# A change to a kernel

A Trainium2 kernel in raw Bass. Each change is traced through the code before it is run; then its result is given, and at the end why.

## The inputs

From the reference program:

~~~python
kernel_name = 'mk_prb_d1_jaxref_r8_cb12b9'
~~~

The reference program's inputs, by name, type and shape:

~~~text
L0_attn_x: float32 [2, 1024, 128]
L0_attn_wq: float32 [128, 1024]
L0_attn_wk_down: float32 [128, 64]
L0_attn_wv_down: float32 [128, 64]
L0_attn_wk_up: float32 [32, 128]
L0_attn_wv_up: float32 [32, 128]
L0_attn_wo: float32 [1024, 128]
L0_ffn_Wqkv: float32 [6, 128, 3072]
L0_ffn_q_scale: float32 [6, 64]
L0_ffn_k_scale: float32 [6, 64]
L0_ffn_Wo: float32 [6, 1024, 128]
L0_ffn_ln_g: float32 [6, 128]
L0_ffn_ln_b: float32 [6, 128]
L0_ffn_W1: float32 [6, 128, 682]
L0_ffn_b1: float32 [6, 682]
L0_ffn_W2: float32 [6, 341, 128]
L0_ffn_b2: float32 [6, 128]
~~~

## The kernel

This version passes the check below. Parts that the changes do not touch are left out, as marked.

~~~python
from contextlib import ExitStack
import numpy as np
import concourse.bass as bass
from concourse import mybir
F32 = mybir.dt.float32
ALU = mybir.AluOpType
ACT = mybir.ActivationFunctionType
AXX = mybir.AxisListType.X
P = 128
B, T, D = 2, 1024, 128
NT = T // P
TILES = B * NT
GH, KV, GD, LAT = 8, 2, 128, 32
REP = GH // KV
G_SCALE = float(GD) ** -0.5
DEPTH, LH, LD, WIN = 6, 16, 64, 32
HALF = LD // 2
NG = LH // 4
NP = LH // 2
NW = P // WIN
QK_SCALE = 8.0
FF = int(D * 4 * 2 / 3)
FJ = [(0, 128), (128, 128), (256, FF - 256)]
CH = 512
NC = B * T // CH
CR = 8
NEG = -1.0e30
C_ID, C_MEAN, C_CAUS, C_SEL, C_ONE, C_CAP, C_HALF = 0, 128, 256, 384, 896, 928, 928 + 64 * NT
C_N = C_HALF + 1
(V_QA, V_QB, V_KA, V_KB, V_NKA, V_NKB, V_G, V_B, V_B1A, V_B1G, V_B2) = 0, 1, 2, 3, 4, 5, 6, 7, 8, 11, 14
V_N = 15
def shape_constants():
    c = np.zeros((P, C_N), np.float32)
    i = np.arange(P)
    c[:, C_ID:C_ID + P] = np.eye(P)
    c[:, C_MEAN:C_MEAN + P] = 1.0 / D
    c[:, C_CAUS:C_CAUS + P] = np.where(i[None, :] <= i[:, None], 3.0e38, NEG)
    for g in range(NG):
        s = np.zeros((P, P), np.float32)
        s[32 * g + i // 32, i] = 1.0
        c[:, C_SEL + P * g:C_SEL + P * (g + 1)] = s
    c[i, C_ONE + i // 32] = 1.0
    r, k = i[:, None] % WIN, np.arange(2 * WIN)[None, :]
    inside = (k >= r) & (k <= r + WIN)
    for n in range(NT):
        ok = inside & ((i[:, None] >= WIN) | (k >= WIN)) if n == 0 else inside
        c[:, C_CAP + 64 * n:C_CAP + 64 * (n + 1)] = np.where(ok, 3.0e38, NEG)
    c[:, C_HALF] = -0.5
    f = np.float32
    half = np.arange(0, LD, 2, dtype=f)
    inv_freq = f(1.0) / np.power(f(10000.0), half / f(LD))
    t = np.arange(T, dtype=f)
    freqs = t[:, None] * inv_freq[None, :]
    base = (half + f(0.4 * LD)) / f(1.4 * LD)
    power = (t - f(T // 2)) / f(WIN // 2)
    scale = np.power(base[None, :], power[:, None])
    cos, sin = np.cos(freqs), np.sin(freqs)
    tabs = [cos * scale, sin * scale, cos / scale, sin / scale]
    tabs = np.stack([np.tile(x.T, (4, 1)) for x in tabs]).astype(f)
    return c, np.ascontiguousarray(tabs)
def build(nc, x, wq, wkd, wvd, wku, wvuT, wo, wqkv, lwo, w1, w2, par, cst_d, tab_d, out):
    ctx = ExitStack()
    with ctx:
        def sb(name, shape):
            return ctx.enter_context(nc.sbuf_tensor(name, shape, F32))
        def sem(name):
            return ctx.enter_context(nc.semaphore(name))
        cst = sb("cst", [P, C_N])
# ... lines 69 to 72 left out
        W2 = sb("W2", [P, 3, D])
        tabs = sb("tabs", [P, 2, 2, 2, T])
        ident = cst[:, C_ID:C_ID + P]
        meanw = cst[:, C_MEAN:C_MEAN + P]
        caus = cst[:, C_CAUS:C_CAUS + P]
        ones4 = cst[:, C_ONE:C_ONE + 32]
        def sel(g):
            return cst[:, C_SEL + P * g:C_SEL + P * (g + 1)]
        X = sb("X", [P, B, T + 1])
        X1 = sb("X1", [P, B, T + 1])
        res = sb("res", [P, TILES, D])
# ... lines 84 to 92 left out
        sq = sb("sq", [P, 2, CH])
        swp = sb("swp", [P, 2, CH])
        ssc = sb("ssc", [P, 2 * P])
        inv = sb("inv", [P, 2 * P])
        rq8 = sb("rq8", [P, 2, LH])
        prob = sb("prob", [P, 2, LH * 64])
        nmax = sb("nmax", [P, LH])
# ... lines 100 to 103 left out
        fs = sb("fs", [P, CH])
        xc = sb("xc", [P, CH])
        fsq = sb("fsq", [P, CH])
        rstd = sb("rstd", [P, CH])
        xn = sb("xn", [P, CH])
        gl = [ptile[:, 0:4, :].rearrange("p a b -> p (a b)"),
              ptile[:, 4:8, :].rearrange("p a b -> p (a b)"),
# ... lines 111 to 130 left out
        banks = ctx.enter_context(nc.psum_tensor("banks", [P, 8 * 512], F32))
        def bk(i):
            return banks[:, 512 * i:512 * i + 512]
        def two(i):
            return banks[:, 512 * i:512 * i + 1024]
        scores_ps = two(3).rearrange("p (h k) -> p h k", h=LH)
        outputs_ps = two(5).rearrange("p (h d) -> p h d", h=LH)
        counted = {
            "pe": ("ln_xT wvo_mm lq_mm lk_mm lkk_mm lvl_mm ls_mm lt_mm ly_mm lo_mm v_mm u_mm ss_mm rqT_mm "
                   "rkb_mm s_mm pt_mm pv_mm ot_mm wo_mm f_mu f_var f_a f_g f_out_mm fin_mm").split(),
            "act": ("xs_cp x_init wvo_cp lx_cp lq_cp lkl_cp lvl_cp ls_exp lt_cp ly_cp v_cp u_sq s_exp pt_cp ot_cp "
                   "f_sq f_gl").split(),
            "dve": ("lo_add st_bn st_ag st_eps ln_x ls_cap ls_max ls_neg ls_rec ls_nrm u_c u_s ss_cl rqT_cp k_nrm s_rq "
                   "s_cap s_max s_sub s_sum s_inv o_nrm wo_add tab_sc f_cp f_xc f_eps f_xn f_aff f_h x_new "
                   "fin_add").split(),
            "pool": ("st_pow zeroed u_rot ss_inv f_pow").split(),
        }
        s = {n: sem(n) for v in counted.values() for n in v}
        def credit(eng, name):
            for n in counted[name]:
                eng.sem_inc(s[n], CR)
        c_in, w_in, ffw_in, qkvw_in, tab_in = (sem(n) for n in ("c_in", "w_in", "ffw_in", "qkvw_in", "tab_in"))
# ... lines 153 to 155 left out
        def slots(eng, layer, slot):
            slot(layer, 0, 0, True, False, False)
            slot(layer, 0, 1, True, True, False)
            with eng.Fori(1, TILES // 2) as k:
                slot(layer, k, 0, True, True, True)
                slot(layer, k, 1, True, True, True)
            slot(layer, TILES // 2, 0, False, True, True)
            slot(layer, TILES // 2, 1, False, False, True)
        def column(n):
            return n * P + n // NT
# ... lines 166 to 168 left out
        def groups(i):
            return (i + 4) // 4
        def done_groups(j):
            return sum(groups(bodies[k][0]) for k in range(j))
        NTR = done_groups(len(bodies))
        @block.sync
        def _(sp):
            for q in kd_in + vd_in:
                sp.sem_inc(q, CR)
            sp.dma_start(cst[:, :], cst_d).then_inc(c_in, 16)
            sp.dma_start(res[:, :, :], x.rearrange("b (t p) d -> p (b t) d", p=P)).then_inc(xl_in, 16)
            sp.dma_start(gwo, wo.rearrange("(h p) n -> p h n", p=P)).then_inc(lat_w, 16)
            sp.dma_start(gwku, wku).then_inc(lat_w, 16)
            sp.dma_start(gwvu, wvuT).then_inc(lat_w, 16)
            with sp.Fori(0, B * KV) as it:
                kv = sp.snap(it % KV)
                sp.wait_ge(s["lvl_mm"], CR + it)
                sp.dma_start(gwq, wq[bass.ds(kv, 1), :, :].rearrange("a p n -> p (a n)")).then_inc(lat_wq, 16)
                sp.dma_start(gwk, wkd[bass.ds(kv, 1), :, :].rearrange("a p n -> p (a n)")).then_inc(lat_wq, 16)
                sp.dma_start(gwv, wvd[bass.ds(kv, 1), :, :].rearrange("a p n -> p (a n)")).then_inc(lat_wq, 16)
            def load_attention(layer):
                sp.dma_start(Wqkv[:, :], wqkv[bass.ds(layer, 1), :, :].rearrange("a p n -> p (a n)")).then_inc(qkvw_in, 16)
                sp.dma_start(Wo[:, :, :], lwo[bass.ds(layer, 1), :, :].rearrange("a (k p) n -> p (a k) n", p=P)).then_inc(qkvw_in, 16)
                for kind in range(2):
                    for fn in range(2):
                        for hf in range(2):
                            sp.dma_start(tabs[:, kind, fn, hf, :], tab_d[2 * kind + fn, :, :]).then_inc(tab_in, 16)
            sp.wait_ge(s["zeroed"], CR + 7)
            load_attention(0)
            with sp.Fori(0, DEPTH) as layer:
                sp.wait_ge(s["x_new"], CR + layer * NC + NC)
                sp.dma_start(parv[:, :], par[bass.ds(layer, 1), :, :].rearrange("a p n -> p (a n)")).then_inc(w_in, 16)
                sp.dma_start(W1[:, :], w1[bass.ds(layer, 1), :, :].rearrange("a p n -> p (a n)")).then_inc(ffw_in, 16)
                sp.dma_start(W2[:, :, :], w2[bass.ds(layer, 1), :, :, :].rearrange("a p k n -> p (a k) n")).then_inc(ffw_in, 16)
                def slot(layer, k, par_, a, b, c):
                    n = k * 2 + par_
                    G, GK = layer * TILES + n, layer * (TILES // 2) + k
                    if a:
                        sp.wait_ge(s["pv_mm"], CR + G - 1)
                        sp.wait_ge(s["v_cp"], CR + G * 2 + 2)
                        for o in range(2):
                            r = 64 * o
                            src = vs[:, par_, 512 * o:512 * (o + 1)]
                            prev = vs[:, 1 - par_, 512 * o:512 * (o + 1)]
                            for w in range(NW):
                                sp.dma_start(vd[par_][r + 32:r + 64, w, o, :], src[32 * w:32 * w + 32, :]).then_inc(vd_in[par_], 16)
                                before = src[32 * w - 32:32 * w, :] if w else prev[96:128, :]
                                sp.dma_start(vd[par_][r:r + 32, w, o, :], before).then_inc(vd_in[par_], 16)
                        sp.wait_ge(s["k_nrm"], CR + G * 2 + 2)
                        for h in range(4):
                            sp.dma_start(kd[par_][32 * h:32 * h + 32, :, h, :], kr[32 * h:32 * h + 32, :, :]).then_inc(kd_in[par_], 16)
                slots(sp, layer, slot)
                following = sp.snap((layer + 1) % DEPTH)
                sp.wait_ge(s["wo_mm"], CR + layer * TILES + TILES)
                sp.wait_ge(s["u_s"], CR + (layer + 1) * TILES * 4)
                load_attention(following)
            sp.wait_ge(qkvw_in, 32 * (DEPTH + 1))
            sp.wait_ge(tab_in, 128 * (DEPTH + 1))
            for g4 in range(TILES // 4):
                sp.wait_ge(s["fin_add"], CR + g4 + 1)
                sp.dma_start(out.rearrange("b (t p) d -> p (b t) d", p=P)[:, 4 * g4:4 * g4 + 4, :],
                             res[:, 4 * g4:4 * g4 + 4, :]).then_inc(out_in, 16)
            sp.wait_ge(out_in, 16 * (TILES // 4))
        @block.gpsimd
        def _(pool):
            credit(pool, "pool")
            pool.memset(X[:, :, 0:1], 0.0).then_inc(s["zeroed"], 1)
            pool.memset(X1[:, :, 0:1], 0.0).then_inc(s["zeroed"], 1)
            pool.memset(vs[:, 1, :], 0.0).then_inc(s["zeroed"], 1)
            pool.wait_ge(c_in, 16)
            pool.wait_ge(s["st_eps"], CR + 1)
            pool.tensor_tensor(rstd[:, 0:TILES], rstd[:, 32:32 + TILES],
                               cst[:, C_HALF:C_HALF + 1].to_broadcast([P, TILES]), ALU.pow).then_inc(s["st_pow"], 1)
            pool.wait_ge(s["lo_add"], CR + B * KV * NT)
            pool.wait_ge(lat_wq, 16 * 3 * B * KV)
            pool.wait_ge(s["lq_mm"], CR + B * KV * 8)
            for i in range(4):
                pool.memset(arena[:, 4096 * i:4096 * (i + 1)], 0.0).then_inc(s["zeroed"], 1)
            with pool.Fori(0, DEPTH) as layer:
                def slot(layer, k, par_, a, b, c):
                    n = k * 2 + par_
                    G, GK = layer * TILES + n, layer * (TILES // 2) + k
                    if not a:
                        return
                    for u in range(4):
                        pool.wait_ge(s["u_s"], CR + G * 4 + u + 1)
                        if u < 2:
                            dst = qr[:, par_, 4 * u:4 * u + 4, :]
                        else:
                            dst = kr[:, 4 * (u - 2):4 * (u - 2) + 4, :]
                        pool.tensor_tensor(dst, dst, swp[:, u % 2, :].rearrange("p (j t) -> p j t", j=4),
                                           ALU.add).then_inc(s["u_rot"], 1)
                    pool.wait_ge(s["ss_cl"], CR + G + 1)
                    pool.tensor_tensor(inv[:, :], ssc[:, :], cst[:, C_HALF:C_HALF + 1].to_broadcast([P, 2 * P]),
                                       ALU.pow).then_inc(s["ss_inv"], 1)
                slots(pool, layer, slot)
                for c in range(NC):
                    F = layer * NC + c
                    pool.wait_ge(s["f_eps"], CR + F + 1)
                    pool.tensor_tensor(rstd[:, :], rstd[:, :], cst[:, C_HALF:C_HALF + 1].to_broadcast([P, CH]),
                                       ALU.pow).then_inc(s["f_pow"], 1)
        @block.scalar
        def _(act):
            credit(act, "act")
            for g4 in range(TILES // 4):
                act.wait_ge(s["ln_xT"], CR + g4 + 1)
                b, t0 = divmod(4 * g4, NT)
                ins = act.activation(X[:, b, 1 + P * t0:1 + P * (t0 + 4)], bk(g4 % 2), ACT.Copy)
# ... lines 277 to 279 left out
            with act.Fori(0, B * KV) as it:
# ... lines 281 to 295 left out
                def exps(j):
                    J = it * len(bodies) + j
                    n = (bodies[j][0] + 1) * P
                    act.wait_ge(s["ls_neg"], CR + J + 1)
                    act.wait_ge(s["lt_mm"], CR + it * NTR + (done_groups(j - 1) if j >= 2 else 0))
                    act.activation(gp[:, j % 2, 0:n], two(2 * (j % 2))[:, 0:n], ACT.Exp, bias=gst[:, 8 + j % 2:9 + j % 2],
                                   scale=G_SCALE, accum_out=gst[:, 12 + j % 2:13 + j % 2]).then_inc(s["ls_exp"], 1)
                def evacuate(j):
                    i, h = bodies[j]
                    if h == 0:
                        act.wait_ge(s["ly_mm"], CR + it * NT + i)
                    for g in range(groups(i)):
                        k = done_groups(j) + g
                        act.wait_ge(s["lt_mm"], CR + it * NTR + k + 1)
                        nb = min(4, i + 1 - 4 * g)
                        act.activation(gpt[:, h, 4 * g:4 * g + nb, :],
                                       bk(4 + k % 2)[:, 0:P * nb].rearrange("p (k t) -> p k t", k=nb), ACT.Copy)\
                           .then_inc(s["lt_cp"], 1)
                    if h == REP - 1:
                        act.wait_ge(s["ly_mm"], CR + it * NT + i + 1)
                        act.wait_ge(s["lo_mm"], CR + it * NT + i)
                        act.activation(gy, bk(6)[:, 256:256 + P], ACT.Copy).then_inc(s["ly_cp"], 1)
                exps(0)
                for j in range(len(bodies)):
                    if j + 1 < len(bodies):
                        exps(j + 1)
                    evacuate(j)
            def shift(layer, n, par_):
                act.wait_ge(s["x_new"], CR + layer * NC + n // 4 + 1)
                act.wait_ge(s["u_mm"], CR + (layer * TILES + n) * 4 - 4)
                act.activation(xs[0:64, par_, :], Xf[0:64, bass.ds(column(n) + 1, P)], ACT.Copy).then_inc(s["xs_cp"], 1)
                act.activation(xs[64:128, par_, :], Xf[64:128, bass.ds(column(n), P)], ACT.Copy).then_inc(s["xs_cp"], 1)
            with act.Fori(0, DEPTH) as layer:
                def slot(layer, k, par_, a, b, c):
                    n = k * 2 + par_
                    G, GK = layer * TILES + n, layer * (TILES // 2) + k
# ... lines 332 to 347 left out
                    if b:
                        act.wait_ge(s["s_sub"], CR + G)
                        act.activation(prob[:, 1 - par_, :], prob[:, 1 - par_, :], ACT.Exp).then_inc(s["s_exp"], 1)
                    if c:
                        for i in range(2):
                            act.wait_ge(s["ot_mm"], CR + (G - 2) * 2 + i + 1)
                            act.activation(otile[:, 4 * i:4 * i + 4, :], bk(7 - 2 * i).rearrange("p (k t) -> p k t", k=4),
                                           ACT.Copy).then_inc(s["ot_cp"], 1)
                def square(G, u):
                    act.wait_ge(s["u_mm"], CR + G * 4 + u + 1)
                    act.wait_ge(s["ss_mm"], CR + G * 4 + u - 1)
                    act.activation(sq[:, u % 2, :], bk(u % 2), ACT.Square).then_inc(s["u_sq"], 1)
                slots(act, layer, slot)
                def ln_square(c):
                    F = layer * NC + c
                    act.wait_ge(s["f_xc"], CR + F + 1)
                    act.wait_ge(s["f_var"], CR + F)
                    act.activation(fsq[:, :], xc[:, :], ACT.Square).then_inc(s["f_sq"], 1)
                ln_square(0)
                for c in range(NC):
                    F = layer * NC + c
                    if c + 1 < NC:
                        ln_square(c + 1)
                    for j, (_, m) in enumerate(FJ):
                        act.wait_ge(s["f_g"], CR + F * 3 + j + 1)
                        act.wait_ge(s["f_h"], CR + F * 3 + j - 2)
                        act.activation(gl[j][0:m, :], bk(3 + j % 2)[0:m, :], ACT.Gelu,
                                       bias=parv[0:m, V_B1G + j:V_B1G + j + 1]).then_inc(s["f_gl"], 1)
        @block.vector
        def _(dve):
            credit(dve, "dve")
            dve.wait_ge(xl_in, 16)
            st6 = fsq[:, 0:6 * TILES].rearrange("p (t k) -> p t k", k=6)
            ag = fs[:, 0:2 * TILES].rearrange("p (t k) -> p t k", k=2)
            for t in range(TILES):
                dve.bn_stats(st6[:, t, :], res[:, t, :]).then_inc(s["st_bn"], 1)
            for t in range(TILES):
                dve.wait_ge(s["st_bn"], CR + t + 1)
                dve.bn_aggr(ag[:, t, :], st6[:, t, :]).then_inc(s["st_ag"], 1)
            dve.wait_ge(s["st_ag"], CR + TILES)
            dve.tensor_scalar(rstd[:, 32:32 + TILES], ag[:, :, 1], 1e-5, None, ALU.add).then_inc(s["st_eps"], 1)
            dve.wait_ge(s["st_pow"], CR + 1)
            xln = prob[:, :, :].rearrange("p a (t d) -> p (a t) d", d=D)
            for t in range(TILES):
                dve.tensor_scalar(xln[:, t, :], res[:, t, :], ag[:, t, 0:1], rstd[:, t:t + 1], ALU.subtract, ALU.mult)\
                   .then_inc(s["ln_x"], 1)
            dve.wait_ge(s["x_init"], CR + TILES // 4)
            dve.sem_inc(s["x_new"], NC)
            def add_out(it, i):
                tile = (it // KV) * NT + i
                r = res[:, bass.ds(tile, 1), :].rearrange("p a d -> p (a d)")
                dve.wait_ge(s["lo_mm"], CR + it * NT + i + 1)
                dve.tensor_tensor(r, bk(7)[:, 0:D], r, ALU.add).then_inc(s["lo_add"], 1)
            with dve.Fori(0, B * KV) as it:
                def peak(j):
                    i, h = bodies[j]
                    J = it * len(bodies) + j
                    n = (i + 1) * P
                    S = two(2 * (j % 2))
                    dve.wait_ge(s["ls_mm"], CR + J + 1)
                    dve.tensor_tensor(S[:, i * P:n], S[:, i * P:n], caus, ALU.min).then_inc(s["ls_cap"], 1)
                    dve.wait_ge(s["ls_cap"], CR + J + 1)
                    dve.reduce_max(gst[:, 4 + j % 2:5 + j % 2], S[:, 0:n], AXX).then_inc(s["ls_max"], 1)
                    dve.wait_ge(s["ls_max"], CR + J + 1)
                    dve.tensor_scalar(gst[:, 8 + j % 2:9 + j % 2], gst[:, 4 + j % 2:5 + j % 2], -G_SCALE, None, ALU.mult)\
                       .then_inc(s["ls_neg"], 1)
                def normalise(j):
                    J = it * len(bodies) + j
                    n = (bodies[j][0] + 1) * P
                    dve.wait_ge(s["ls_exp"], CR + J + 1)
                    dve.reciprocal(gst[:, 16 + j % 2:17 + j % 2], gst[:, 12 + j % 2:13 + j % 2]).then_inc(s["ls_rec"], 1)
                    dve.wait_ge(s["ls_rec"], CR + J + 1)
                    dve.tensor_scalar(gp[:, j % 2, 0:n], gp[:, j % 2, 0:n], gst[:, 16 + j % 2:17 + j % 2], None, ALU.mult)\
                       .then_inc(s["ls_nrm"], 1)
# ... lines 422 to 430 left out
            with dve.Fori(0, DEPTH) as layer:
                dve.wait_ge(w_in, layer * 16 + 16)
                dve.wait_ge(tab_in, layer * 128 + 128)
                dve.tensor_scalar(parv[:, V_NKA:V_NKA + 1], parv[:, V_QB:V_QB + 1], -1.0, None, ALU.mult).then_inc(s["tab_sc"], 1)
                dve.tensor_scalar(parv[:, V_NKB:V_NKB + 1], parv[:, V_KB:V_KB + 1], -1.0, None, ALU.mult).then_inc(s["tab_sc"], 1)
# ... lines 436 to 463 left out
                def slot(layer, k, par_, a, b, c):
                    n = k * 2 + par_
                    G, GK = layer * TILES + n, layer * (TILES // 2) + k
# ... lines 467 to 481 left out
                    if b:
                        cap = cst[:, bass.ds(((n - 1) % NT) * 64 + C_CAP, 64)]
                        dve.wait_ge(s["s_rq"], CR + G)
                        dve.tensor_tensor(sm3, sm3, cap.rearrange("p (o k) -> p o k", o=1).to_broadcast([P, LH, 64]),
                                          ALU.min).then_inc(s["s_cap"], 1)
                        dve.wait_ge(s["s_cap"], CR + G)
                        dve.reduce_max(nmax[:, :], sm3, AXX).then_inc(s["s_max"], 1)
                        dve.wait_ge(s["s_max"], CR + G)
                        dve.tensor_tensor(sm3, sm3, nmax[:, :].rearrange("p (h o) -> p h o", o=1).to_broadcast([P, LH, 64]),
                                          ALU.subtract).then_inc(s["s_sub"], 1)
                    if a:
                        dve.wait_ge(s["ss_mm"], CR + G * 4 + 4)
                        dve.tensor_scalar(ssc[:, :], bk(2)[:, 0:2 * P], 1e-24, None, ALU.max).then_inc(s["ss_cl"], 1)
                    if c:
                        dve.wait_ge(s["pv_mm"], CR + G - 1)
                        dve.wait_ge(s["s_inv"], CR + G - 1)
                        dve.tensor_tensor(osb[:, :, :], outputs_ps,
                                          den[:, par_, :].rearrange("p (h o) -> p h o", o=1).to_broadcast([P, LH, LD]),
                                          ALU.mult).then_inc(s["o_nrm"], 1)
                    if a:
                        dve.wait_ge(s["rqT_mm"], CR + G + 1)
                        dve.tensor_scalar(rq8[:, par_, :].rearrange("p (g h) -> p g h", g=NG),
                                          bk(2)[:, 0:P].rearrange("p (g h) -> p g h", g=NG)[:, :, 0:4], QK_SCALE, None,
                                          ALU.mult).then_inc(s["rqT_cp"], 1)
                    if b:
                        dve.wait_ge(s["s_exp"], CR + G)
                        dve.reduce_sum(den[:, 1 - par_, :], sm3, AXX).then_inc(s["s_sum"], 1)
                        dve.wait_ge(s["s_sum"], CR + G)
                        dve.reciprocal(den[:, 1 - par_, :], den[:, 1 - par_, :]).then_inc(s["s_inv"], 1)
                    if a:
                        dve.wait_ge(s["rkb_mm"], CR + G + 1)
# ... lines 513 to 524 left out
                def shifted(c):
                    F = layer * NC + c
                    b, t0 = divmod(c * CH, T)
                    dve.wait_ge(s["wo_add"], CR + layer * TILES + TILES)
                    dve.tensor_copy(fs[0:64, :], X1[0:64, b, 1 + t0:1 + t0 + CH]).then_inc(s["f_cp"], 1)
                    dve.tensor_copy(fs[64:128, :], X1[64:128, b, t0:t0 + CH]).then_inc(s["f_cp"], 1)
                    dve.wait_ge(s["f_mu"], CR + F + 1)
                    dve.wait_ge(s["f_cp"], CR + F * 2 + 2)
                    dve.tensor_tensor(xc[:, :], bk(2), fs[:, :], ALU.subtract).then_inc(s["f_xc"], 1)
                def variance(c):
                    F = layer * NC + c
                    dve.wait_ge(s["f_var"], CR + F + 1)
                    dve.tensor_scalar(rstd[:, :], bk(2), 1e-5, None, ALU.add).then_inc(s["f_eps"], 1)
                def affine(c):
                    F = layer * NC + c
                    dve.wait_ge(s["f_pow"], CR + F + 1)
                    dve.scalar_tensor_tensor(xn[:, :], xc[:, :], -1.0, rstd[:, :], ALU.mult, ALU.mult).then_inc(s["f_xn"], 1)
                    dve.wait_ge(s["f_xn"], CR + F + 1)
                    dve.tensor_scalar(xn[:, :], xn[:, :], parv[:, V_G:V_G + 1], parv[:, V_B:V_B + 1], ALU.mult, ALU.add)\
                       .then_inc(s["f_aff"], 1)
                def gated(c, j):
                    F = layer * NC + c
                    m = FJ[j][1]
                    dve.wait_ge(s["f_a"], CR + F * 3 + j + 1)
                    dve.wait_ge(s["f_gl"], CR + F * 3 + j + 1)
                    dve.wait_ge(s["f_out_mm"], CR + F)
                    dve.scalar_tensor_tensor(hb[j][0:m, :], bk(j % 2)[0:m, :], parv[0:m, V_B1A + j:V_B1A + j + 1],
                                             gl[j][0:m, :], ALU.add, ALU.mult).then_inc(s["f_h"], 1)
# ... lines 553 to 555 left out
                for c in range(NC):
                    F = layer * NC + c
# ... lines 558 to 577 left out
        def _(pe):
            credit(pe, "pe")
            def mm(o, l, r, start=True, stop=True):
                return pe.matmul(o, l, r, start=start, stop=stop)
# ... lines 582 to 619 left out
                def scores(j):
                    i, h = bodies[j]
                    n = (i + 1) * P
                    if j >= 2:
                        pe.wait_ge(s["ls_exp"], CR + it * len(bodies) + j - 1)
                    for k in range(0, n, 512):
                        w = min(512, n - k)
                        ins = mm(two(2 * (j % 2))[:, k:k + w], gq[:, h, P * i:P * i + P], gk[:, k:k + w])
                    ins.then_inc(s["ls_mm"], 1)
# ... lines 629 to 640 left out
                        pe.wait_ge(s["lt_cp"], CR + it * NTR + done_groups(j + 1))
# ... lines 642 to 648 left out
                def project(i):
                    pe.wait_ge(s["ly_cp"], CR + it * NT + i + 1)
                    pe.wait_ge(s["lo_add"], CR + it * NT + i)
                    mm(bk(7)[:, 0:D], gy, gvo[:, bass.ds(it % KV, 1), :].rearrange("p a n -> p (a n)")).then_inc(s["lo_mm"], 1)
# ... lines 653 to 663 left out
            with pe.Fori(0, DEPTH) as layer:
                def unit(G, par_, u):
                    if u < 2:
                        pe.wait_ge(s["v_cp"], CR + G * 2 + 1 + u)
                    else:
                        pe.wait_ge(s["u_s"], CR + G * 4 + u - 1)
                    for j in range(4):
                        w = Wqkv[:, (4 * u + j) * P:(4 * u + j + 1) * P]
                        ins = mm(bk(u % 2)[:, P * j:P * j + P], w, xs[:, par_, :])
                    ins.then_inc(s["u_mm"], 1)
                def square_sums(G, u):
                    if u == 0:
                        pe.wait_ge(s["k_nrm"], CR + G * 2)
                    pe.wait_ge(s["u_sq"], CR + G * 4 + u + 1)
                    for gg in range(2):
                        g = 2 * (u % 2) + gg
                        for a_ in range(2):
                            ins = mm(bk(2)[32 * g:32 * g + 32, P * (u // 2):P * (u // 2) + P], ones4,
                                     sq[:, u % 2, P * (2 * gg + a_):P * (2 * gg + a_ + 1)], a_ == 0, a_ == 1)
                    ins.then_inc(s["ss_mm"], 1)
                def slot(layer, k, par_, a, b, c):
                    n = k * 2 + par_
                    G, GK = layer * TILES + n, layer * (TILES // 2) + k
# ... lines 687 to 741 left out
                    if c:
                        pe.wait_ge(s["o_nrm"], CR + G - 1)
                        for i in range(2):
                            for k in range(4):
                                pr = 4 * i + k
                                ins = pe.transpose(bk(7 - 2 * i)[:, P * k:P * k + P],
                                                   osb[:, 2 * pr:2 * pr + 2, :].rearrange("p a d -> p (a d)"), ident)
                            ins.then_inc(s["ot_mm"], 1)
                    if a:
                        pe.wait_ge(s["ss_inv"], CR + G + 1)
                        pe.transpose(bk(2)[:, 0:P], inv[:, 0:P], ident).then_inc(s["rqT_mm"], 1)
                    if c:
                        pe.wait_ge(s["ot_cp"], CR + (G - 1) * 2)
                        for k in range(NP):
                            ins = mm(bk(6)[:, 0:P], Wo[:, k, :], otile[:, k, :], k == 0, k == NP - 1)
                        ins.then_inc(s["wo_mm"], 1)
                    if a:
                        pe.wait_ge(s["rqT_cp"], CR + G + 1)
                        for g in range(NG):
                            ins = mm(bk(2)[:, P * g:P * g + P], sel(g), inv[:, P:2 * P])
                        ins.then_inc(s["rkb_mm"], 1)
                pe.wait_ge(qkvw_in, layer * 32 + 32)
                slots(pe, layer, slot)
                def mean(c):
                    F = layer * NC + c
                    pe.wait_ge(s["f_cp"], CR + F * 2 + 2)
                    if c == 0:
                        pe.wait_ge(s["k_nrm"], CR + (layer + 1) * TILES * 2)
                        pe.wait_ge(ffw_in, layer * 32 + 32)
                    else:
                        pe.wait_ge(s["f_eps"], CR + F)
                    mm(bk(2), meanw, fs[:, :]).then_inc(s["f_mu"], 1)
                def var(c):
                    F = layer * NC + c
                    pe.wait_ge(s["f_sq"], CR + F + 1)
                    mm(bk(2), meanw, fsq[:, :]).then_inc(s["f_var"], 1)
                def up(c, j):
                    F = layer * NC + c
                    j0, m = FJ[j]
                    pe.wait_ge(s["f_aff"], CR + F + 1)
                    if c == 0 and j < 2:
                        pe.wait_ge(s["u_s"], CR + (layer + 1) * TILES * 4)
                        pe.wait_ge(s["s_rq"], CR + (layer + 1) * TILES)
                    pe.wait_ge(s["f_h"], CR + F * 3 + (j - 1 if j == 2 else 0))
                    mm(bk(3 + j % 2)[0:m, :], W1[:, FF + j0:FF + j0 + m], xn[:, :]).then_inc(s["f_g"], 1)
                    mm(bk(j % 2)[0:m, :], W1[:, j0:j0 + m], xn[:, :]).then_inc(s["f_a"], 1)
                mean(0)
                var(0)
                for c in range(NC):
                    F = layer * NC + c
                    more = c + 1 < NC
                    if more:
# ... lines 794 to 796 left out
                    if more:
                        var(c + 1)
                    up(c, 2)
                    if c == 0:
                        pe.wait_ge(s["wo_add"], CR + (layer + 1) * TILES)
                        pe.wait_ge(s["ot_cp"], CR + (layer + 1) * TILES * 2)
                    if c >= 2:
                        pe.wait_ge(s["x_new"], CR + NC + F - 1)
                    for j, (j0, m) in enumerate(FJ):
                        pe.wait_ge(s["f_h"], CR + F * 3 + j + 1)
# ... lines 807 to 816 left out
_OUT = ("out_0_dram", (B, T, D))
def kernel(L0_attn_x, L0_attn_wq, L0_attn_wk_down, L0_attn_wv_down, L0_attn_wk_up, L0_attn_wv_up, L0_attn_wo,
# ... lines 819 to 829 left out
    for col, src, half in ((V_QA, L0_ffn_q_scale, 0), (V_QB, L0_ffn_q_scale, 1), (V_KA, L0_ffn_k_scale, 0),
                           (V_KB, L0_ffn_k_scale, 1)):
        par[:, :, col] = np.tile(a(src)[:, HALF * half:HALF * (half + 1)], (1, 4))
# ... lines 833 to 836 left out
    cst, tabs = shape_constants()
    ins = {
        "x": a(L0_attn_x),
        "wq": a(L0_attn_wq).reshape(D, KV, REP * GD).transpose(1, 0, 2),
        "wkd": a(L0_attn_wk_down).reshape(D, KV, LAT).transpose(1, 0, 2),
        "wvd": a(L0_attn_wv_down).reshape(D, KV, LAT).transpose(1, 0, 2),
        "wku": a(L0_attn_wk_up),
# ... lines 844 to 855 left out
    for name, arr in ins.items():
        arr = np.ascontiguousarray(arr)
        arrays[f"in_{name}_dram"] = arr
        args.append(nc.dram_tensor(f"in_{name}_dram", arr.shape, mybir.dt.from_np(arr.dtype), kind="ExternalInput").ap())
    args.append(nc.dram_tensor(_OUT[0], _OUT[1], F32, kind="ExternalOutput").ap())
# ... lines 861 to 864 left out
~~~

## The check

Each version is built for the chip and then run in the instruction-level simulator with its race detector on. The run must end, and the outputs must be finite and agree with the reference within bounds. A version can fail by a data race, a semaphore race, a deadlock, NaN or inf, wrong values, a read of memory that it has not written, or a refusal by the build. The simulator fills memory that was never written with NaN and refuses most reads of bytes that still belong to an earlier tile.

## Change 1, to the kernel above

~~~diff
--- before.py
+++ after.py
@@ -25,27 +25,23 @@
 NC = B * T // CH
 CR = 8
 NEG = -1.0e30
-C_ID, C_MEAN, C_CAUS, C_SEL, C_ONE, C_CAP, C_HALF = 0, 128, 256, 384, 896, 928, 928 + 64 * NT
-C_N = C_HALF + 1
+C_ID, C_CEN, C_CAUS, C_ONE, C_CAP, C_MEAN = 0, 128, 256, 384, 416, 416 + 64 * NT
+C_N = C_MEAN + 1
 (V_QA, V_QB, V_KA, V_KB, V_NKA, V_NKB, V_G, V_B, V_B1A, V_B1G, V_B2) = 0, 1, 2, 3, 4, 5, 6, 7, 8, 11, 14
 V_N = 15
 def shape_constants():
     c = np.zeros((P, C_N), np.float32)
     i = np.arange(P)
     c[:, C_ID:C_ID + P] = np.eye(P)
-    c[:, C_MEAN:C_MEAN + P] = 1.0 / D
+    c[:, C_CEN:C_CEN + P] = np.eye(P) - 1.0 / D
+    c[:, C_MEAN] = 1.0 / D
     c[:, C_CAUS:C_CAUS + P] = np.where(i[None, :] <= i[:, None], 3.0e38, NEG)
-    for g in range(NG):
-        s = np.zeros((P, P), np.float32)
-        s[32 * g + i // 32, i] = 1.0
-        c[:, C_SEL + P * g:C_SEL + P * (g + 1)] = s
     c[i, C_ONE + i // 32] = 1.0
     r, k = i[:, None] % WIN, np.arange(2 * WIN)[None, :]
     inside = (k >= r) & (k <= r + WIN)
     for n in range(NT):
         ok = inside & ((i[:, None] >= WIN) | (k >= WIN)) if n == 0 else inside
         c[:, C_CAP + 64 * n:C_CAP + 64 * (n + 1)] = np.where(ok, 3.0e38, NEG)
-    c[:, C_HALF] = -0.5
     f = np.float32
     half = np.arange(0, LD, 2, dtype=f)
     inv_freq = f(1.0) / np.power(f(10000.0), half / f(LD))
@@ -73,11 +69,10 @@
         W2 = sb("W2", [P, 3, D])
         tabs = sb("tabs", [P, 2, 2, 2, T])
         ident = cst[:, C_ID:C_ID + P]
-        meanw = cst[:, C_MEAN:C_MEAN + P]
+        centre = cst[:, C_CEN:C_CEN + P]
+        meanw = cst[:, C_MEAN:C_MEAN + 1]
         caus = cst[:, C_CAUS:C_CAUS + P]
         ones4 = cst[:, C_ONE:C_ONE + 32]
-        def sel(g):
-            return cst[:, C_SEL + P * g:C_SEL + P * (g + 1)]
         X = sb("X", [P, B, T + 1])
         X1 = sb("X1", [P, B, T + 1])
         res = sb("res", [P, TILES, D])
@@ -93,7 +88,8 @@
         sq = sb("sq", [P, 2, CH])
         swp = sb("swp", [P, 2, CH])
         ssc = sb("ssc", [P, 2 * P])
-        inv = sb("inv", [P, 2 * P])
+        rs = sb("rs", [P, 4, 2 * LH])
+        rke = sb("rke", [P, NG, 4, HALF])
         rq8 = sb("rq8", [P, 2, LH])
         prob = sb("prob", [P, 2, LH * 64])
         nmax = sb("nmax", [P, LH])
@@ -104,7 +100,8 @@
         fs = sb("fs", [P, CH])
         xc = sb("xc", [P, CH])
         fsq = sb("fsq", [P, CH])
-        rstd = sb("rstd", [P, CH])
+        fr = sb("fr", [P, 4, NT])
+        fre = sb("fre", [P, 4, P])
         xn = sb("xn", [P, CH])
         gl = [ptile[:, 0:4, :].rearrange("p a b -> p (a b)"),
               ptile[:, 4:8, :].rearrange("p a b -> p (a b)"),
@@ -136,14 +133,14 @@
         scores_ps = two(3).rearrange("p (h k) -> p h k", h=LH)
         outputs_ps = two(5).rearrange("p (h d) -> p h d", h=LH)
         counted = {
-            "pe": ("ln_xT wvo_mm lq_mm lk_mm lkk_mm lvl_mm ls_mm lt_mm ly_mm lo_mm v_mm u_mm ss_mm rqT_mm "
-                   "rkb_mm s_mm pt_mm pv_mm ot_mm wo_mm f_mu f_var f_a f_g f_out_mm fin_mm").split(),
-            "act": ("xs_cp x_init wvo_cp lx_cp lq_cp lkl_cp lvl_cp ls_exp lt_cp ly_cp v_cp u_sq s_exp pt_cp ot_cp "
+            "pe": ("ln_xT wvo_mm lq_mm lk_mm lkk_mm lvl_mm ls_mm lt_mm ly_mm lo_mm v_mm u_mm ss_mm ssT_mm "
+                   "rkb_mm s_mm pt_mm pv_mm ot_mm wo_mm f_mu f_rb f_var f_a f_g f_out_mm fin_mm").split(),
+            "act": ("xs_cp x_init wvo_cp lx_cp lq_cp lkl_cp lvl_cp ls_exp lt_cp ly_cp v_cp u_sq s_exp pt_cp ot_cp ss_cp rk_cp f_re f_xc "
                    "f_sq f_gl").split(),
-            "dve": ("lo_add st_bn st_ag st_eps ln_x ls_cap ls_max ls_neg ls_rec ls_nrm u_c u_s ss_cl rqT_cp k_nrm s_rq "
-                   "s_cap s_max s_sub s_sum s_inv o_nrm wo_add tab_sc f_cp f_xc f_eps f_xn f_aff f_h x_new "
+            "dve": ("lo_add st_bn st_ag st_eps ln_x ls_cap ls_max ls_neg ls_rec ls_nrm u_c u_s rs_0 rs_n rs_f ss_cl rqT_cp k_nrm s_rq "
+                   "s_cap s_max s_sub s_sum s_inv o_nrm wo_add tab_sc f_cp f_eps f_xn f_aff f_h x_new "
                    "fin_add").split(),
-            "pool": ("st_pow zeroed u_rot ss_inv f_pow").split(),
+            "pool": ("zeroed u_rot").split(),
         }
         s = {n: sem(n) for v in counted.values() for n in v}
         def credit(eng, name):
@@ -235,10 +232,6 @@
             pool.memset(X[:, :, 0:1], 0.0).then_inc(s["zeroed"], 1)
             pool.memset(X1[:, :, 0:1], 0.0).then_inc(s["zeroed"], 1)
             pool.memset(vs[:, 1, :], 0.0).then_inc(s["zeroed"], 1)
-            pool.wait_ge(c_in, 16)
-            pool.wait_ge(s["st_eps"], CR + 1)
-            pool.tensor_tensor(rstd[:, 0:TILES], rstd[:, 32:32 + TILES],
-                               cst[:, C_HALF:C_HALF + 1].to_broadcast([P, TILES]), ALU.pow).then_inc(s["st_pow"], 1)
             pool.wait_ge(s["lo_add"], CR + B * KV * NT)
             pool.wait_ge(lat_wq, 16 * 3 * B * KV)
             pool.wait_ge(s["lq_mm"], CR + B * KV * 8)
@@ -258,15 +251,7 @@
                             dst = kr[:, 4 * (u - 2):4 * (u - 2) + 4, :]
                         pool.tensor_tensor(dst, dst, swp[:, u % 2, :].rearrange("p (j t) -> p j t", j=4),
                                            ALU.add).then_inc(s["u_rot"], 1)
-                    pool.wait_ge(s["ss_cl"], CR + G + 1)
-                    pool.tensor_tensor(inv[:, :], ssc[:, :], cst[:, C_HALF:C_HALF + 1].to_broadcast([P, 2 * P]),
-                                       ALU.pow).then_inc(s["ss_inv"], 1)
                 slots(pool, layer, slot)
-                for c in range(NC):
-                    F = layer * NC + c
-                    pool.wait_ge(s["f_eps"], CR + F + 1)
-                    pool.tensor_tensor(rstd[:, :], rstd[:, :], cst[:, C_HALF:C_HALF + 1].to_broadcast([P, CH]),
-                                       ALU.pow).then_inc(s["f_pow"], 1)
         @block.scalar
         def _(act):
             credit(act, "act")
@@ -348,11 +333,19 @@
                     if b:
                         act.wait_ge(s["s_sub"], CR + G)
                         act.activation(prob[:, 1 - par_, :], prob[:, 1 - par_, :], ACT.Exp).then_inc(s["s_exp"], 1)
+                    if a:
+                        act.wait_ge(s["ss_mm"], CR + G * 4 + 4)
+                        act.activation(ssc[:, :], bk(2)[:, 0:2 * P], ACT.Copy).then_inc(s["ss_cp"], 1)
                     if c:
                         for i in range(2):
                             act.wait_ge(s["ot_mm"], CR + (G - 2) * 2 + i + 1)
                             act.activation(otile[:, 4 * i:4 * i + 4, :], bk(7 - 2 * i).rearrange("p (k t) -> p k t", k=4),
                                            ACT.Copy).then_inc(s["ot_cp"], 1)
+                    if a:
+                        act.wait_ge(s["rs_n"], CR + (G + 1) * 11)
+                        act.activation(rke[:, :, :, :].rearrange("p g h r -> p (g h) r"),
+                                       rs[:, 2, LH:2 * LH].rearrange("p (h o) -> p h o", o=1).to_broadcast([P, LH, HALF]),
+                                       ACT.Copy).then_inc(s["rk_cp"], 1)
                 def square(G, u):
                     act.wait_ge(s["u_mm"], CR + G * 4 + u + 1)
                     act.wait_ge(s["ss_mm"], CR + G * 4 + u - 1)
@@ -360,15 +353,23 @@
                 slots(act, layer, slot)
                 def ln_square(c):
                     F = layer * NC + c
-                    act.wait_ge(s["f_xc"], CR + F + 1)
-                    act.wait_ge(s["f_var"], CR + F)
-                    act.activation(fsq[:, :], xc[:, :], ACT.Square).then_inc(s["f_sq"], 1)
+                    act.wait_ge(s["f_mu"], CR + F + 1)
+                    act.wait_ge(s["f_xn"], CR + F)
+                    act.activation(xc[:, :], bk(2), ACT.Copy).then_inc(s["f_xc"], 1)
+                    act.activation(fsq[:, :], bk(2), ACT.Square).then_inc(s["f_sq"], 1)
+                def spread_rstd(c):
+                    act.wait_ge(s["rs_f"], CR + (layer * NC + c + 1) * 11)
+                    act.activation(fre[:, :, :], fr[:, 2, 0:4].rearrange("p (t o) -> p t o", o=1).to_broadcast([P, 4, P]),
+                                   ACT.Copy).then_inc(s["f_re"], 1)
                 ln_square(0)
+                spread_rstd(0)
                 for c in range(NC):
                     F = layer * NC + c
                     if c + 1 < NC:
                         ln_square(c + 1)
                     for j, (_, m) in enumerate(FJ):
+                        if j == 2 and c + 1 < NC:
+                            spread_rstd(c + 1)
                         act.wait_ge(s["f_g"], CR + F * 3 + j + 1)
                         act.wait_ge(s["f_h"], CR + F * 3 + j - 2)
                         act.activation(gl[j][0:m, :], bk(3 + j % 2)[0:m, :], ACT.Gelu,
@@ -376,6 +377,19 @@
         @block.vector
         def _(dve):
             credit(dve, "dve")
+            def rsqrt(w, n, name, count):
+                x, h, y, q = (w[:, k, 0:n] for k in range(4))
+                dve.tensor_scalar(h, x, -0.5, None, ALU.mult).then_inc(s[name], 1)
+                dve.tensor_scalar(y.bitcast(mybir.dt.int32), x.bitcast(mybir.dt.int32), -0.5, float(0x5F3759DF),
+                                  ALU.mult, ALU.add).then_inc(s[name], 1)
+                for k in range(3):
+                    dve.wait_ge(s[name], count + 3 * k + 2)
+                    dve.tensor_tensor(q, y, y, ALU.mult).then_inc(s[name], 1)
+                    dve.wait_ge(s[name], count + 3 * k + 3)
+                    dve.tensor_tensor(q, q, h, ALU.mult).then_inc(s[name], 1)
+                    dve.wait_ge(s[name], count + 3 * k + 4)
+                    dve.scalar_tensor_tensor(y, q, 1.5, y, ALU.add, ALU.mult).then_inc(s[name], 1)
+                dve.wait_ge(s[name], count + 11)
             dve.wait_ge(xl_in, 16)
             st6 = fsq[:, 0:6 * TILES].rearrange("p (t k) -> p t k", k=6)
             ag = fs[:, 0:2 * TILES].rearrange("p (t k) -> p t k", k=2)
@@ -385,11 +399,12 @@
                 dve.wait_ge(s["st_bn"], CR + t + 1)
                 dve.bn_aggr(ag[:, t, :], st6[:, t, :]).then_inc(s["st_ag"], 1)
             dve.wait_ge(s["st_ag"], CR + TILES)
-            dve.tensor_scalar(rstd[:, 32:32 + TILES], ag[:, :, 1], 1e-5, None, ALU.add).then_inc(s["st_eps"], 1)
-            dve.wait_ge(s["st_pow"], CR + 1)
+            dve.tensor_scalar(rs[:, 0, 0:TILES], ag[:, :, 1], 1e-5, None, ALU.add).then_inc(s["st_eps"], 1)
+            dve.wait_ge(s["st_eps"], CR + 1)
+            rsqrt(rs, TILES, "rs_0", CR)
             xln = prob[:, :, :].rearrange("p a (t d) -> p (a t) d", d=D)
             for t in range(TILES):
-                dve.tensor_scalar(xln[:, t, :], res[:, t, :], ag[:, t, 0:1], rstd[:, t:t + 1], ALU.subtract, ALU.mult)\
+                dve.tensor_scalar(xln[:, t, :], res[:, t, :], ag[:, t, 0:1], rs[:, 2, t:t + 1], ALU.subtract, ALU.mult)\
                    .then_inc(s["ln_x"], 1)
             dve.wait_ge(s["x_init"], CR + TILES // 4)
             dve.sem_inc(s["x_new"], NC)
@@ -489,9 +504,6 @@
                         dve.wait_ge(s["s_max"], CR + G)
                         dve.tensor_tensor(sm3, sm3, nmax[:, :].rearrange("p (h o) -> p h o", o=1).to_broadcast([P, LH, 64]),
                                           ALU.subtract).then_inc(s["s_sub"], 1)
-                    if a:
-                        dve.wait_ge(s["ss_mm"], CR + G * 4 + 4)
-                        dve.tensor_scalar(ssc[:, :], bk(2)[:, 0:2 * P], 1e-24, None, ALU.max).then_inc(s["ss_cl"], 1)
                     if c:
                         dve.wait_ge(s["pv_mm"], CR + G - 1)
                         dve.wait_ge(s["s_inv"], CR + G - 1)
@@ -499,10 +511,14 @@
                                           den[:, par_, :].rearrange("p (h o) -> p h o", o=1).to_broadcast([P, LH, LD]),
                                           ALU.mult).then_inc(s["o_nrm"], 1)
                     if a:
-                        dve.wait_ge(s["rqT_mm"], CR + G + 1)
-                        dve.tensor_scalar(rq8[:, par_, :].rearrange("p (g h) -> p g h", g=NG),
-                                          bk(2)[:, 0:P].rearrange("p (g h) -> p g h", g=NG)[:, :, 0:4], QK_SCALE, None,
-                                          ALU.mult).then_inc(s["rqT_cp"], 1)
+                        dve.wait_ge(s["ssT_mm"], CR + G + 1)
+                        dve.wait_ge(s["rk_cp"], CR + G)
+                        dve.tensor_scalar(rs[:, 0, :].rearrange("p (g h) -> p g h", g=2 * NG),
+                                          bk(2)[:, 0:2 * P].rearrange("p (g h) -> p g h", g=2 * NG)[:, :, 0:4], 1e-24, None,
+                                          ALU.max).then_inc(s["ss_cl"], 1)
+                        dve.wait_ge(s["ss_cl"], CR + G + 1)
+                        rsqrt(rs, 2 * LH, "rs_n", CR + G * 11)
+                        dve.tensor_scalar(rq8[:, par_, :], rs[:, 2, 0:LH], QK_SCALE, None, ALU.mult).then_inc(s["rqT_cp"], 1)
                     if b:
                         dve.wait_ge(s["s_exp"], CR + G)
                         dve.reduce_sum(den[:, 1 - par_, :], sm3, AXX).then_inc(s["s_sum"], 1)
@@ -526,19 +542,20 @@
                     F = layer * NC + c
                     b, t0 = divmod(c * CH, T)
                     dve.wait_ge(s["wo_add"], CR + layer * TILES + TILES)
+                    dve.wait_ge(s["f_mu"], CR + F)
                     dve.tensor_copy(fs[0:64, :], X1[0:64, b, 1 + t0:1 + t0 + CH]).then_inc(s["f_cp"], 1)
                     dve.tensor_copy(fs[64:128, :], X1[64:128, b, t0:t0 + CH]).then_inc(s["f_cp"], 1)
-                    dve.wait_ge(s["f_mu"], CR + F + 1)
-                    dve.wait_ge(s["f_cp"], CR + F * 2 + 2)
-                    dve.tensor_tensor(xc[:, :], bk(2), fs[:, :], ALU.subtract).then_inc(s["f_xc"], 1)
                 def variance(c):
                     F = layer * NC + c
                     dve.wait_ge(s["f_var"], CR + F + 1)
-                    dve.tensor_scalar(rstd[:, :], bk(2), 1e-5, None, ALU.add).then_inc(s["f_eps"], 1)
+                    dve.wait_ge(s["f_re"], CR + F)
+                    dve.tensor_scalar(fr[:, 0, 0:4], bk(7)[:, 0:4], 1e-5, None, ALU.add).then_inc(s["f_eps"], 1)
+                    dve.wait_ge(s["f_eps"], CR + F + 1)
+                    rsqrt(fr, 4, "rs_f", CR + F * 11)
                 def affine(c):
                     F = layer * NC + c
-                    dve.wait_ge(s["f_pow"], CR + F + 1)
-                    dve.scalar_tensor_tensor(xn[:, :], xc[:, :], -1.0, rstd[:, :], ALU.mult, ALU.mult).then_inc(s["f_xn"], 1)
+                    dve.wait_ge(s["f_rb"], CR + F + 1)
+                    dve.tensor_tensor(xn[:, :], bk(7), xc[:, :], ALU.mult).then_inc(s["f_xn"], 1)
                     dve.wait_ge(s["f_xn"], CR + F + 1)
                     dve.tensor_scalar(xn[:, :], xn[:, :], parv[:, V_G:V_G + 1], parv[:, V_B:V_B + 1], ALU.mult, ALU.add)\
                        .then_inc(s["f_aff"], 1)
@@ -748,17 +765,18 @@
                                                    osb[:, 2 * pr:2 * pr + 2, :].rearrange("p a d -> p (a d)"), ident)
                             ins.then_inc(s["ot_mm"], 1)
                     if a:
-                        pe.wait_ge(s["ss_inv"], CR + G + 1)
-                        pe.transpose(bk(2)[:, 0:P], inv[:, 0:P], ident).then_inc(s["rqT_mm"], 1)
+                        pe.wait_ge(s["ss_cp"], CR + G + 1)
+                        pe.transpose(bk(2)[:, 0:P], ssc[:, 0:P], ident)
+                        pe.transpose(bk(2)[:, P:2 * P], ssc[:, P:2 * P], ident).then_inc(s["ssT_mm"], 1)
                     if c:
                         pe.wait_ge(s["ot_cp"], CR + (G - 1) * 2)
                         for k in range(NP):
                             ins = mm(bk(6)[:, 0:P], Wo[:, k, :], otile[:, k, :], k == 0, k == NP - 1)
                         ins.then_inc(s["wo_mm"], 1)
                     if a:
-                        pe.wait_ge(s["rqT_cp"], CR + G + 1)
+                        pe.wait_ge(s["rk_cp"], CR + G + 1)
                         for g in range(NG):
-                            ins = mm(bk(2)[:, P * g:P * g + P], sel(g), inv[:, P:2 * P])
+                            ins = pe.transpose(bk(2)[:, P * g:P * g + P], rke[:, g, :, :].rearrange("p h r -> p (h r)"), ident)
                         ins.then_inc(s["rkb_mm"], 1)
                 pe.wait_ge(qkvw_in, layer * 32 + 32)
                 slots(pe, layer, slot)
@@ -769,12 +787,24 @@
                         pe.wait_ge(s["k_nrm"], CR + (layer + 1) * TILES * 2)
                         pe.wait_ge(ffw_in, layer * 32 + 32)
                     else:
-                        pe.wait_ge(s["f_eps"], CR + F)
-                    mm(bk(2), meanw, fs[:, :]).then_inc(s["f_mu"], 1)
+                        pe.wait_ge(s["f_sq"], CR + F)
+                    mm(bk(2), centre, fs[:, :]).then_inc(s["f_mu"], 1)
                 def var(c):
                     F = layer * NC + c
                     pe.wait_ge(s["f_sq"], CR + F + 1)
-                    mm(bk(2), meanw, fsq[:, :]).then_inc(s["f_var"], 1)
+                    if c == 0:
+                        pe.wait_ge(s["ot_cp"], CR + (layer + 1) * TILES * 2)
+                    else:
+                        pe.wait_ge(s["f_xn"], CR + F)
+                    for k in range(4):
+                        ins = mm(bk(7)[:, k:k + 1], fsq[:, P * k:P * k + P], meanw)
+                    ins.then_inc(s["f_var"], 1)
+                def rstd_rows(c):
+                    F = layer * NC + c
+                    pe.wait_ge(s["f_re"], CR + F + 1)
+                    for k in range(4):
+                        ins = pe.transpose(bk(7)[:, P * k:P * k + P], fre[:, k, :], ident)
+                    ins.then_inc(s["f_rb"], 1)
                 def up(c, j):
                     F = layer * NC + c
                     j0, m = FJ[j]
@@ -787,6 +817,7 @@
                     mm(bk(j % 2)[0:m, :], W1[:, j0:j0 + m], xn[:, :]).then_inc(s["f_a"], 1)
                 mean(0)
                 var(0)
+                rstd_rows(0)
                 for c in range(NC):
                     F = layer * NC + c
                     more = c + 1 < NC
@@ -797,6 +828,8 @@
                     if more:
                         var(c + 1)
                     up(c, 2)
+                    if more:
+                        rstd_rows(c + 1)
                     if c == 0:
                         pe.wait_ge(s["wo_add"], CR + (layer + 1) * TILES)
                         pe.wait_ge(s["ot_cp"], CR + (layer + 1) * TILES * 2)
~~~

### Trace

1. Hunks in order.
- Constants: `C_SEL` and `C_HALF` go. `C_CEN` holds eye - 1/D, and `C_MEAN` becomes one column.
- Views and buffers: `centre` and a one-column `meanw`. `inv` and `rstd` go; `rs` [P,4,32], `rke` [P,4,4,32], `fr` [P,4,8] and `fre` [P,4,P] come.
- Semaphores: out `rqT_mm`, `st_pow`, `ss_inv`, `f_pow`; in `ssT_mm`, `f_rb`, `ss_cp`, `rk_cp`, `f_re`, `rs_0`, `rs_n`, `rs_f`. `f_xc` moves to act.
- pool: three pow blocks go, and `c_in` and `st_eps` waits with them.
- act: copies bank 2 to `ssc`, `rs` to `rke`, bank 2 to `xc` and `fsq`, `fr` to `fre`.
- dve: `rsqrt`; the initial norm; `ss_cl` now follows `ssT_mm`; new `shifted`, `variance`, `affine`.
- pe: two transposes of `ssc`, four of `rke`; centred mean; variance columns and rstd rows in bank 7.

2. Space. `cst` goes from 1441 to 929 floats; 768 floats leave with `inv` and `rstd`; 128+512+32+512 = 1184 arrive. The total falls by 96 floats per partition. Four more semaphores on net is a small growth.

3. `rsqrt` counts. h and y give 2, then three rounds of 3, in all 11. The first round waits count+2, +3, +4; the second +5, +6, +7; the last +8, +9, +10; the end +11. For G=0 the base is 8 and the end 19; for G=95 the base is 1053 and the end 1064, equal to act's `CR + (G + 1) * 11`. Other counters in passing code run higher (`vd_in`). Every read of y or q follows a wait for its write, as the Trainium skill's Vector engine page requires of a same-engine read-after-write.

4. Is the integer seed accurate? That page says VectorE computes in fp32 and integers are exact only below 2^24. The sum is near 1.6e9 for x near 1, where rounding costs about 64 units of the bit pattern, under 1e-5 relative. Three Newton rounds take about 3.4% to 0.2%, 5e-6, then fp32 noise. h is -x/2, so `(q + 1.5) * y` is the right step. At x=1e-24, y² is 1e24: finite.

5. Initial norm. `rs[:, 0, 0:16]` is written and `st_eps` waited at 9; the scalar read is `rs[:, 2, t:t+1]`, with `rs_0` at 19 first. Pool's deleted `c_in` wait guarded its own `C_HALF`. Could PE's read of `ident` for `ln_xT` have depended on it through `st_pow`? PE's opening lines are left out; this cannot be settled from the page.

6. Slot, bank 2. `ss_mm` reaches G*4+4, act copies columns 0:256 and increments `ss_cp`, PE waits `CR + G + 1` and transposes both halves into the same columns. All 128 partitions are written, since `ones4` has 32 columns per group. After the transpose, head h of group g is column 32g+h; `[:, :, 0:4]` with g=8 picks 16 q and 16 k values in the old order. The clamp still precedes the root.

7. `rke`. Act spreads `rs[:, 2, 16:32]` 32-fold; transposing `rke[:, g]` puts head h in rows 32h..32h+31, exactly what `sel(g)` gave. PE overwrites bank 2 only after `rk_cp`, which follows `rs_n`, which follows dve's wait on `ss_cl`: the dve read is over.

8. Reuse at G+1. Does act overwrite `rke` while PE still transposes it? It waits `rs_n` of G+1, hence `ssT_mm` of G+1, issued after G's `rkb_mm`; the skill's TensorE page has matmuls completing in program order. `ssc` is covered the same way by `ss_mm`. dve rewrites `rs[:, 0]` only after `rk_cp >= CR + G`, so act's read of `rs[:, 2]` is finished. The reader of `rq8` is in left-out lines, and whether it waits on `rqT_cp` is not shown.

9. Slot deadlock? act: `s_exp`, `ss_cp`, `ot_cp`, `rk_cp`. dve: `s_sub`, `o_nrm`, `ssT_mm` wait, `rs_n`, `s_exp` wait. pe: `ot_mm`, `ssT_mm`, `wo_mm`, `rkb_mm`. s_sub frees s_exp and ss_cp; o_nrm frees ot_mm; then ssT_mm, rs_n, rk_cp, rkb_mm. No cycle in the printed lines. In the first slot c is false and the same chain is shorter; in the last a is false and none of it runs.

10. FFN values. `centre` is symmetric, so bank 2 holds x minus mean. Variance: fsq block (128 by 128) transposed times 1/D gives 128 tokens by 1, in bank 7 columns 0..3. `fre[:, k, :]` transposed gives token rstd on every partition. `bk(7) * xc` has the right sign, with one PSUM input.

11. FFN ordering, chunk 0 to 1. `fs`: `shifted(1)` waits `f_mu >= CR+1`, so mean(0) has read it. Bank 2: mean(1) waits `f_sq >= CR+1`; act issues the `xc` copy before the square on a strict FIFO queue. `fsq`: ln_square(1) waits `f_mu >= CR+2`, after var(0) on PE. `xc`: it waits `f_xn >= CR+1`, so affine(0) has read it. Bank 7: var(1) waits `f_xn >= CR+1`; rstd_rows waits `f_re`, behind `rs_f`, behind `f_eps`. Var(0) waits every `ot_cp` of the layer. The same offsets hold at chunk 3 and into the next layer, as F carries on.

12. `fr` and `fre`. variance(1) waits `f_re >= CR+1`, after act read `fr`. Act rewrites `fre` after `rs_f` at 30, which follows `f_var` of chunk 1, behind rstd_rows(0).

13. FFN deadlock? act does spread_rstd(0) before ln_square(1), so `f_rb` and affine(0) do not depend on it. spread_rstd(c+1) stands before the third Gelu: it needs variance(c+1), and variance must precede `gated(c, 2)` on dve, which waits for that Gelu. dve's loop is left out; PE's `var(c + 1)` before `up(c, 2)` agrees with that order but does not prove it.

14. Does `f_out_mm` use bank 7? Its bank is in left-out lines. Its c==0 waits, `wo_add` (bank 6) and `ot_cp` (banks 5 and 7), do not tell 5 from 7, so this remains open.

15. Weighing. No printed line yields a fault. The riskiest new access is bank 7, shared by variance columns and rstd rows; `pe.wait_ge(s["f_xn"], CR + F)` and `f_re` close it among the printed users. Residual doubt sits in the omitted dve loop, the output bank and PE's `c_in` wait; a deadlock or race there is possible. The forecast is a pass.

Verdict before the run: it passes the check (chance of passing: 81 in 100).

### Result

The version failed with a data race.

~~~text
RaceCondition: Single-core race (core 0)
READ(X) without proper synchronization with prior op WRITE(X) which is Pool instruction #5, but this READ is only synchronized with Pool instructions through #4.
Prior Instruction I-304 :  PL Memset out=[dt.float32@X_set:[[2050, 128], [1025, 2]]] mode=Const constant=0  update:S[zeroed]++1
Current Instruction I-924 : ACT Activation out=[dt.float32@xs_set+16384:[[256, 64], [1, 128]]] in=[dt.float32@X_set+131200:[[2050, 64], [1, 128]], 0, 1, 0] func=ActivationFunctionType.Copy  update:S[xs_cp]++1
~~~

## Trying a fix

The message sets ACT's read of `X` in `shift` against Pool's memset of `X[:, :, 0:1]`, Pool #5; ACT is ordered only through #4. The first `column(n)` read of partitions 64 to 127 starts at column 0. Its `x_new` wait once carried that memset: Pool's queue, `st_pow`, DVE's norm, then `x_new`. Deleting the `st_pow` instruction broke this; SP's `zeroed` wait comes too late. ACT needs `zeroed` at `CR + 3`, since three unconditional memsets precede Pool's first wait. Waiting in ACT covers every later shift; `X1` already reaches DVE through `tab_in`. The deleted `ss_inv` likewise carried all four `u_rot` increments to `k_nrm`, through `rkb_mm`. Its lines are omitted and likely relied on this, so DVE gets `CR + G * 4 + 4` there.

~~~diff
--- before.py
+++ after.py
@@ -256,4 +256,5 @@
         def _(act):
             credit(act, "act")
+            act.wait_ge(s["zeroed"], CR + 3)
             for g4 in range(TILES // 4):
                 act.wait_ge(s["ln_xT"], CR + g4 + 1)
@@ -526,4 +527,5 @@
                         dve.reciprocal(den[:, 1 - par_, :], den[:, 1 - par_, :]).then_inc(s["s_inv"], 1)
                     if a:
+                        dve.wait_ge(s["u_rot"], CR + G * 4 + 4)
                         dve.wait_ge(s["rkb_mm"], CR + G + 1)
                         dve.wait_ge(s["u_rot"], CR + G * 4 + 4)
~~~

ACT now follows all three opening memsets, which wait for nothing, so the new wait cannot block. The later `zeroed` increments come from the same Pool queue, after those counted. The `u_rot` wait needs only this slot's `u_s` increments, which the rotated keys require before `k_nrm` anyway. No space or semaphore is added. The remaining risk is another ordering lost in the slots or the omitted FFN loop, which the failed run had not reached. Chance of passing: 82 in 100.

The patched version passed the check.

The run confirms that the two waits together suffice; it was not run on a chip. The `zeroed` wait cures the fault and keeps the change whole. `CR + 1` would count the `X` memset alone, so `CR + 3` adds a little order. The added `u_rot` wait rests on a guess at the left-out `k_nrm` lines, and that guess was wrong. The patch's own context prints the same `dve.wait_ge(s["u_rot"], CR + G * 4 + 4)` just after the `rkb_mm` wait, so those lines did not rely on `ss_inv` and the added wait only repeats one that was there. A `zeroed` wait on dve before `dve.sem_inc(s["x_new"], NC)` is another place to mend.

## Why change 1 failed

The rule that decides the case is that a read of what another engine wrote needs a wait that follows from the write, whatever time lies between them. It comes from the message, and the Trainium skill's architecture overview agrees that engines synchronise only through semaphores. Before the change, Pool issued the memsets ahead of its pow, and dve's later `sem_inc` passed that order on. Harm on a chip is unclear: the memset is issued at the start and the read follows the whole latent phase, so a stale column is possible but unlikely (not run).

The trace in hindsight. Step 5 went wrong. It looked at the deleted Pool block and asked only whether "PE's read of `ident` for `ln_xT`" had leaned on it through `st_pow`. What else that semaphore ordered was not asked. Step 1 listed the lost `c_in` and `st_eps` waits but not the deleted `dve.wait_ge(s["st_pow"], CR + 1)`. The printed `shift` shows both of its waits, and its second copy reads from `column(n)`, which is 0 for tile 0 and 1025 for tile 8, the two zeroed columns.

Step 15's "No printed line yields a fault" is therefore false. Step 4 misplaces a number: for x near 1 the seed's constant is near 1.6e9, but the sum is near 1.06e9; its rounding conclusion stands. Step 9's "none of it runs" is too wide: in the last slot c is true, so `o_nrm`, `ot_mm`, `ot_cp` and `wo_mm` still run; its finding of no cycle is not affected.

The trace did not ask what `ss_inv` had carried from `u_rot` either. That gap held no fault, because dve already waits on `u_rot` for all four units right after its `rkb_mm` wait, as the context of the patch shows.

To carry over. When a change deletes a semaphore or the instruction that increments it, list every earlier access on that engine's queue that was ordered through it, and find for each later access on another engine that conflicts with it a wait that still covers it.
